# A change to a kernel

A Trainium2 kernel in Tile for eight cores. Each change is traced through the code before it is run; then its result is given, and at the end why.

## The inputs

From the reference program:

~~~python
kernel_name = 'mk_adaln_d1_jaxref_r8_7e01bd'
~~~

The reference program's inputs, by name, type and shape, before any split over the cores:

~~~text
L0_attn_x: bfloat16 [16, 256, 256]
L0_attn_w_qkv: bfloat16 [768, 256]
L0_attn_b_qkv: bfloat16 [768]
L0_attn_w_o: bfloat16 [256, 256]
L0_attn_b_o: bfloat16 [256]
L0_ffn_router_w: bfloat16 [8, 256]
L0_ffn_gate_w: bfloat16 [8, 512, 256]
L0_ffn_up_w: bfloat16 [8, 512, 256]
L0_ffn_down_w: bfloat16 [8, 256, 512]
L0_c: bfloat16 [16, 256]
L0_wmod: bfloat16 [256, 1536]
~~~

## The kernel

This version passes the check below. Parts that the changes do not touch are left out, as marked.

~~~python
from concourse import mybir
from concourse.kernels.custom_comms.operand import get_peer_info
from concourse.libnrt import PhysicalAddress
from concourse.replica_groups import logical_to_physical_core_id
from concourse.masks import make_identity, make_upper_triangular
BF = mybir.dt.bfloat16
F32 = mybir.dt.float32
I32 = mybir.dt.int32
EN = mybir.EngineType
ACT = mybir.ActivationFunctionType
ALU = mybir.AluOpType
X = mybir.AxisListType.X
P = 128
E = 8
def input_shard_spec():
    rows = ("core_a", "core_b", "hbm")
    return {"L0_attn_x": (rows, None, None), "L0_c": (rows, None)}
def kernel(tc, ins, outs):
    nc = tc.nc
    V, S, G, T, SY = nc.vector, nc.scalar, nc.gpsimd, nc.tensor, nc.sync
    x, c = ins["L0_attn_x"], ins["L0_c"]
    wqkv, bqkv = ins["L0_attn_w_qkv"], ins["L0_attn_b_qkv"]
# ... lines 23 to 31 left out
    ):
        def ps(tag, dt=F32):
            return pp.tile([P, 512 if dt == F32 else 1024], dt, name=f"ps{tag}" + ("" if dt == F32 else "h"), tag=tag, bufs={"A": 4, "B": 2, "C": 2}[tag])
        x_sb = cp.tile([P, 4, 256], BF, name="x_sb")
        xv = x[:, :, :].rearrange("b (n p) d -> p (b n) d", p=P)
        SY.dma_start(out=x_sb[:, 0:2, :], in_=xv[:, 0:2, :])
        cT = cp.tile([P, 2, 2], BF, name="cT")
        S.dma_start(out=cT[:].rearrange("p b k -> p (b k)"), in_=c[:, :].rearrange("b (k p) -> p (b k)", p=P), allow_slow_non_contiguous=True)
        wm = [cp.tile([P, 2, 512], BF, name=f"wm{i}") for i in range(3)]
        wmv = wmod[:, :].rearrange("(k p) m -> p k m", p=P)
        S.dma_start(out=wm[0][:], in_=wmv[:, :, 0:512])
        SY.dma_start(out=x_sb[:, 2:4, :], in_=xv[:, 2:4, :])
        S.preload_act_table(ACT.Silu)
        wT = cp.tile([P, 2, 768], BF, name="wT")
        SY.dma_start_transpose(out=wT[:], in_=wqkv[:, :])
        rows = cp.tile([8, P], BF, name="rows")
        G.dma_start(out=rows[0:6, :], in_=bqkv[:].rearrange("(n p) -> n p", p=P))
        G.dma_start(out=rows[6:8, :], in_=bo[:].rearrange("(n p) -> n p", p=P))
        rw_n = cp.tile([8, 256], BF, name="rw_n")
        SY.dma_start(out=rw_n[:], in_=rw[:, :])
        wo_n = cp.tile([P, 2, 256], BF, name="wo_n")
# ... lines 53 to 56 left out
        for e in range(E):
            for lst, nm, src, shp in ((gT, "g", gw, [P, 2, 512]), (uT, "u", uw, [P, 2, 512]), (dT, "d", dw, [P, 4, 256])):
                t = cp.tile(shp, BF, name=f"{nm}T{e}")
                SY.dma_start_transpose(out=t[:], in_=src[e])
                lst.append(t)
        dz = cp.tile([P, 512], BF, name="dz")
        V.memset(dz[:], 0.0)
        def warm(dst, n):
            for _ in range(n):
                T.matmul(dst, lhsT=dz[:, 0:P], rhs=dz[:, 0 : dst.free_size()], start=True, stop=True, skip_group_check=True)
        pz = ps("B")
        warm(pz[:], 7)
        mhalf = cp.tile([P, 4], F32, name="mhalf")
        V.memset(mhalf[:], -0.5)
        ident = cp.tile([P, P], BF, name="ident")
        make_identity(nc, ident[:])
        upper = cp.tile([P, P], BF, name="upper")
        make_upper_triangular(nc, upper[:])
        slot = cp.tile([P, 1], F32, name="slot")
        sl32 = cp.tile([P, 1], I32, name="sl32")
        G.iota(sl32[:], [[1, 1]], base=1, channel_multiplier=1)
        io32 = cp.tile([P, P], I32, name="io32")
        G.iota(io32[:], [[1, P]], base=1, channel_multiplier=0)
        vp = [cp.tile([P, 2, 16, 17], BF, name=f"vp{b}") for b in range(2)]
        for b in range(2):
            V.memset(vp[b][:, :, :, 16:17], 1.0)
        onesq = cp.tile([P, P], BF, name="onesq")
        iota1 = cp.tile([P, P], BF, name="iota1")
        tri = cp.tile([P, 8, 8], F32, name="tri")
        half = cp.tile([P, 2], F32, name="half")
        iv = ident[:].rearrange("p (j n r) -> p n j r", n=2, r=16)
        V.memset(tri[:], 0.0)
        mone = cp.tile([P, 1], F32, name="mone")
        V.memset(mone[:], -1.0)
        V.memset(onesq[:], 1.0)
        eps = cp.tile([P, 1], F32, name="eps")
        V.memset(eps[:], 1e-5)
        hm = cp.tile([P, 2, 4], F32, name="hm")
        def half_masks():
            for n in range(2):
                V.tensor_reduce(hm[:, n, :], iv[:, n], X, ALU.add)
            V.tensor_reduce(half[:], hm[:], X, ALU.add)
        for e in range(1, 8):
            V.memset(tri[:, e, 0:e], 1e-30)
        scf = cp.tile([P, 2, 2], F32, name="scf")
        sch = cp.tile([P, 2, 2], BF, name="sch")
        scl = cp.tile([P, 2, 2], BF, name="scl")
# ... lines 104 to 106 left out
        def mod_part(i, tag):
            pm = ps(tag)
            for m in range(4):
                for n, (k, sc) in enumerate(parts):
                    T.matmul(pm[:, 2 * m : 2 * m + 2], lhsT=wm[i][:, k, 128 * m : 128 * m + 128], rhs=sc[:, :, k], start=n == 0, stop=n == 3)
            return pm
        def mod_copy(i, pm):
            md = cp.tile([P, 2, 2, 2], F32, name=f"mod{i}")
            V.tensor_copy(md[:], pm[:, 0:8].rearrange("p (w k b) -> p w k b", w=2, k=2))
            return md[:, 0], md[:, 1]
        c1 = cp.tile([P, 2, 2], F32, name="c1")
        gab = cp.tile([P, 2, 2, 2], F32, name="gab")
        gaa = cp.tile([P, 2, 2, 2], F32, name="gaa")
        gas = cp.tile([P, 2, 2, 2], F32, name="gas")
        ga = gab[:, 0]
        bcol = cp.tile([P, 4, 2, 2], F32, name="bcol")
        brow = cp.tile([16, P], F32, name="brow")
        bdram = nc.dram_tensor("brow_dram", [16 * P], F32)
        ident32 = cp.tile([P, P], F32, name="ident32")
        bc = cp.tile([P, 4, 2, 256], F32, name="bc")
        def mod_rest(mod1, mod2):
            (ga_r, sb), (cb, gb_r) = mod1, mod2
            for i, src in enumerate((ga_r, gb_r)):
                V.scalar_tensor_tensor(gaa[:, i], src, -1.0, src, ALU.mult, ALU.max)
                V.tensor_scalar(gas[:, i], src, 0.0, 2.0, ALU.is_ge, ALU.mult)
            V.tensor_scalar(gaa[:], gaa[:], 0.25, None, ALU.max)
            V.scalar_tensor_tensor(gab[:], gas[:], -1.0, gaa[:], ALU.add, ALU.mult)
        def mod_cols(mod1, mod2):
            sb, cb = mod1[1], mod2[0]
            dst = [bcol[:, n].rearrange("p b k -> p k b") for n in range(4)]
            V.tensor_scalar(dst[0], cb, 1.0, None, ALU.add)
            V.tensor_copy(dst[1], sb)
            mod_rest(mod1, mod2)
            V.tensor_copy(dst[2], gab[:, 1])
            V.reciprocal(dst[3], gab[:, 1])
        def mod_rows():
            pr = ps("C")
            T.transpose(pr[0:16, 0:P], bcol[:].rearrange("p n b k -> p (n b k)"), ident32[:])
            V.tensor_copy(brow[:], pr[0:16, 0:P])
            scale_wo(0)
            G.dma_start(out=bdram[:].rearrange("(r p) -> r p", p=P), in_=brow[:])
            scale_wo(1)
            G.dma_start(out=bc[:].rearrange("p n b d -> p (n b d)"), in_=bdram[:].partition_broadcast(P))
        cols = cp.tile([P, 8], BF, name="cols")
        kb = cp.tile([P, 2], F32, name="kb")
        qb = cp.tile([P, 2], F32, name="qb")
        bog = cp.tile([P, 2, 2], BF, name="bog")
        rT = cp.tile([P, 2, 8], BF, name="rT")
        woT = [cp.tile([P, 2, 256], BF, name=f"woT{b}") for b in range(2)]
        def bias_columns():
            pt = ps("C", BF)
            T.transpose(pt[:, 0:8], rows[:], ident[0:8, 0:8])
            V.tensor_copy(cols[:], pt[:, 0:8])
            V.tensor_copy(qb[:], cols[:, 0:2])
            V.tensor_copy(kb[:], cols[:, 2:4])
        wogs = [cp.tile([P, 2, 256], BF, name=f"wog{b}") for b in range(2)]
        def scale_wo(b):
            for k in range(2):
                G.tensor_scalar(wogs[b][:, k, :], wo_n[:, k, :], ga[:, k, b : b + 1], None, ALU.mult)
        def out_weights_a(b):
            wog = wogs[b]
            pt = ps("C", BF)
            for t in range(2):
                for k in range(2):
                    T.transpose(pt[:, 256 * t + 128 * k : 256 * t + 128 * k + 128], wog[:, k, 128 * t : 128 * t + 128], ident[:])
            V.tensor_copy(woT[b][:], pt[:, 0:512].rearrange("p (t e) -> p t e", t=2))
        def out_weights_b():
            pb = ps("C")
# ... lines 175 to 178 left out
            bg = wp.tile([P, 2, 2], F32, name="bg")
            V.tensor_tensor(bg[:], ga, cols[:, 6:8].unsqueeze(2).to_broadcast([P, 2, 2]), ALU.mult)
            V.tensor_tensor(bog[:], bg[:], pb[:, 0:4].rearrange("p (m b) -> p m b", m=2), ALU.add)
            pr = ps("C", BF)
# ... lines 183 to 185 left out
        def rstd(mv, n, nm):
            rs = wp.tile([P, n], F32, name=f"rs{nm}")
            V.tensor_scalar(rs[:], mv[:, :, 1], 1e-5, None, ALU.add)
            G.tensor_tensor(rs[:], rs[:], mhalf[:, 0:n], ALU.pow)
            return rs
        hT = cp.tile([P, 2, 2, 256], BF, name="hT")
        mv1 = cp.tile([P, 4, 2], F32, name="mv1")
        hn1 = [cp.tile([P, 2, 256], BF, name=f"hn1{b}") for b in range(2)]
        rs1 = cp.tile([P, 4], F32, name="rs1")
        def norm1(b):
            st = wp.tile([P, 2, 6], F32, name="st1")
            two = slice(2 * b, 2 * b + 2)
            for i in range(2):
                V.bn_stats(st[:, i, :], x_sb[:, 2 * b + i, :])
            for i in range(2):
                V.bn_aggr(mv1[:, 2 * b + i, :], st[:, i, :])
            V.tensor_scalar(rs1[:, two], mv1[:, two, 1], 1e-5, None, ALU.add)
            G.tensor_tensor(rs1[:, two], rs1[:, two], mhalf[:, 0:2], ALU.pow)
        def center1(n):
            V.tensor_scalar(hn1[n // 2][:, n % 2, :], x_sb[:, n, :], mv1[:, n, 0:1], rs1[:, n : n + 1], ALU.subtract, ALU.mult)
        def modulate1(b):
            pts = [ps("C", BF) for k in range(2)]
            for k, pt in enumerate(pts):
                for i in range(2):
                    T.transpose(pt[:, 128 * i : 128 * i + 128], hn1[b][:, i, 128 * k : 128 * k + 128], ident[:])
            for k, pt in enumerate(pts):
                if b == 0 and k == 0:
                    S.activation(hT[:, k, b, :], pt[:, 0:256], ACT.Identity, bias=sa[:, k, b : b + 1], scale=c1[:, k, b : b + 1])
                else:
                    V.tensor_scalar(hT[:, k, b, :], pt[:, 0:256], c1[:, k, b : b + 1], sa[:, k, b : b + 1], ALU.mult, ALU.add)
        qT = cp.tile([P, 2, 2, 2, 256], BF, name="qT")
        kT = cp.tile([P, 2, 2, 256], BF, name="kT")
        def proj_qk(t, b, tags):
            pk = ps(tags[0])
            pq = ps(tags[1]) if len(tags) > 1 else pk
            o = 0 if len(tags) > 1 else 256
            for w, dst in ((1, pk[:, 0:256]), (0, pq[:, o : o + 256])):
                for k in range(2):
                    T.matmul(dst, lhsT=wT[:, k, 256 * w + 128 * t : 256 * w + 128 * t + 128], rhs=hT[:, k, b, :], start=k == 0, stop=k == 1)
            if len(tags) > 1:
                S.activation(kT[:, t, b, :], pk[:, 0:256], ACT.Identity, bias=kb[:, t : t + 1])
            else:
                V.tensor_scalar(kT[:, t, b, :], pk[:, 0:256], kb[:, t : t + 1], None, ALU.add)
            for n in range(2):
                V.tensor_scalar(qT[:, n, t, b, :], pq[:, o : o + 256], qb[:, t : t + 1], half[:, n : n + 1], ALU.add, ALU.mult)
        def proj_v(b):
            pv = ps("C")
            for i in range(2):
                for k in range(2):
                    T.matmul(pv[:, 256 * i : 256 * i + 256], lhsT=hT[:, k, b, 128 * i : 128 * i + 128], rhs=wT[:, k, 512:768], start=k == 0, stop=k == 1)
            V.tensor_copy(vp[b][:, :, :, 0:16], pv[:].rearrange("p (i h r) -> p i h r", i=2, r=16))
        class Group:
            pass
        order = [8 * t + 4 * jj + 2 * j + n for t in range(2) for jj in range(2) for n in range(2) for j in range(2)]
        def scores(G_):
            G_.p = {}
            for o in range(0, 16, 2):
                heads = order[o : o + 2]
                scs = [ps("A") for h in heads]
                for kt in range(2):
                    for h, sc in zip(heads, scs):
                        t, j, n = h // 8, h % 8 // 2, h % 2
                        r = slice(32 * j, 32 * j + 32)
                        T.matmul(sc[:, 256 * kt : 256 * kt + 256], lhsT=kT[r, t, G_.g, 128 * kt : 128 * kt + 128], rhs=qT[r, n, t, G_.g, :], start=True, stop=True)
                for h, sc in zip(heads, scs):
                    G_.p[h] = wp.tile([P, 2, 2, P], BF, name="pT", tag=f"pT{h}", bufs=1)
                    S.activation(G_.p[h][:], sc[:].rearrange("p (k i q) -> p k i q", i=2, k=2), ACT.Exp, scale=0.25)
                yield
        def weigh(G_):
            G_.po = [ps("B") for b in range(2)]
            yield
            for o in range(0, 16, 2):
                for h in order[o : o + 2]:
                    for i in range(2):
                        for kt in range(2):
                            T.matmul(G_.po[i][:, 17 * h : 17 * h + 17], lhsT=G_.p[h][:, kt, i, :], rhs=vp[G_.g][:, kt, h, :], start=kt == 0, stop=kt == 1, skip_group_check=True)
                yield
        def chain(G_, slow=False):
# ... lines 264 to 267 left out
            def inputs(tag, last):
                po = ps(tag)
                for i in range(2):
                    T.matmul(po[:, 256 * i : 256 * i + 256], lhsT=ident[:], rhs=x_sb[:, 2 * g + i, :], start=i == 0, stop=False, skip_group_check=True)
                for i in range(2):
                    for k in range(2):
                        o = 256 * i + 128 * k
                        T.matmul(po[:, o : o + 128], lhsT=bog[:, k, g : g + 1].to_broadcast([P, P]), rhs=ident[:], start=False, stop=last, skip_group_check=True)
                return po
            def flip(dst, src):
                pt = ps("C", BF)
                ptv = pt[:, 0:512].rearrange("p (k q) -> p k q", k=2)
                for i in range(2):
                    for k in range(2):
                        T.transpose(ptv[:, k, 128 * i : 128 * i + 128], src(i, k), ident[:])
                evac(dst[:], ptv)
            G_.x1 = cp.tile([P, 2, 256], F32, name=f"x1{sfx}")
            po = inputs("C", not ahead)
            if not ahead:
                S.copy(G_.x1[:], po[:].rearrange("p (i d) -> p i d", i=2))
            yield
            on = wp.tile([P, 2, 16, 16], BF, name="on")
            G_.rc = cp.tile([P, 2, 16], F32, name=f"rc{sfx}")
            povs = [po[:, 0:272].rearrange("p (h r) -> p h r", r=17) for po in G_.po]
            for b, pov in enumerate(povs):
                V.reciprocal(G_.rc[:, b, :], pov[:, :, 16])
            for b, pov in enumerate(povs):
                V.tensor_tensor(on[:, b], pov[:, :, 0:16], G_.rc[:, b, :].unsqueeze(2).to_broadcast([P, 16, 16]), ALU.mult)
            yield
            oT = wp.tile([P, 2, 256], BF, name="oT")
            flip(oT, lambda i, k: on[:, i, 8 * k : 8 * k + 8, :])
            yield
            if not ahead:
                po = ps("B")
            for i in range(2):
                for k in range(2):
                    T.matmul(po[:, 256 * i : 256 * i + 256], lhsT=oT[:, k, 128 * i : 128 * i + 128], rhs=woT[g][:, k, :], start=not ahead and i == 0 and k == 0, stop=k == 1, skip_group_check=True)
            x1 = po[:].rearrange("p (i d) -> p i d", i=2)
            yield
            st = wp.tile([P, 2, 6], F32, name="st")
            mv = wp.tile([P, 2, 2], F32, name="mv")
            if not ahead:
                V.tensor_tensor(G_.x1[:], G_.x1[:], x1, ALU.add)
                x1 = G_.x1[:]
            for i in range(2):
                V.bn_stats(st[:, i, :], x1[:, i, :])
            for i in range(2):
                V.bn_aggr(mv[:, i, :], st[:, i, :])
            rs = rstd(mv, 2, "f")
            G_.x1_copy = lambda: S.copy(G_.x1[:], x1)
            if slow:
                G_.x1_copy()
            hc = wp.tile([P, 2, 256], F32, name="hc")
            h2 = cp.tile([P, 2, 256], BF, name=f"h2{sfx}")
            def center():
                for i in range(2):
                    V.scalar_tensor_tensor(hc[:, i, :], x1[:, i, :], mv[:, i, 0:1], c1b[:, g, :], ALU.subtract, ALU.mult)
            if ahead:
                center()
            yield
            if not ahead:
                center()
            for i in range(2):
                V.scalar_tensor_tensor(h2[:, i, :], hc[:, i, :], rs[:, i : i + 1], sbb[:, g, :], ALU.mult, ALU.add)
            yield
            G_.h2T = h2T = wp.tile([P, 2, 256], BF, name="h2T")
            flip(h2T, lambda i, k: h2[:, i, 128 * k : 128 * k + 128])
            yield
            pl = ps("C")
            for i in range(2):
                for k in range(2):
                    T.matmul(pl[:, 8 * i : 8 * i + 8], lhsT=h2T[:, k, 128 * i : 128 * i + 128], rhs=rT[:, k, :], start=k == 0, stop=k == 1)
            lg = pl[:, 0:16].rearrange("p (i e) -> p i e", i=2)
            yield
            mx = wp.tile([P, 2], F32, name="mx")
            pe = wp.tile([P, 2, 8], F32, name="pe")
            z = wp.tile([P, 2], F32, name="z")
            z9 = wp.tile([P, 2], F32, name="z9")
            q = wp.tile([P, 2, 8, 8], F32, name="cmpq")
            sx = wp.tile([P, 2, 8], F32, name="sx")
            mask = cp.tile([P, 2, 8], BF, name=f"mask{sfx}")
            w = cp.tile([P, 2, 8], F32, name=f"w{sfx}")
            sl = wp.tile([P, 2, 8], F32, name="sl")
# ... lines 351 to 353 left out
            si = wp.tile([P, 2, 8], F32, name="si")
# ... lines 355 to 374 left out
            pc = ps("C")
# ... lines 376 to 378 left out
                warm(ps("A")[:, 0:256], 4)
            V.reciprocal(z[:], z[:])
            G_.pw = cp.tile([P, 2, 8, 2], F32, name=f"pw{g}")
# ... lines 382 to 384 left out
            sel = wp.tile([P, 2, E, P], BF, name="sel")
            G_.hg = cp.tile([P, 2, E, P], BF, name=f"hg{g}")
            yield
            def select(e2, eng=V, n=2):
                for i in range(2):
                    for e in range(e2, e2 + n):
                        eng.tensor_scalar(sel[:, i, e, :], iota1[:], G_.pos[:, i, e : e + 1], None, ALU.is_equal)
            def gather(e2, evac, n=2):
                pg = ps("C")
                m = 128 * n
                for k in range(2):
                    for i in range(2):
                        T.matmul(pg[:, m * k : m * k + m], lhsT=h2[:, i, 128 * k : 128 * k + 128], rhs=sel[:, i, e2 : e2 + n, :], start=i == 0, stop=i == 1)
                evac(G_.hg[:, :, e2 : e2 + n, :], pg[:, 0 : 2 * m].rearrange("p (k e s) -> p k e s", k=2, e=n))
# ... lines 399 to 419 left out
        def spread(G_):
            G_.selT = cp.tile([P, E, 2, P], BF, name=f"selT{G_.g}")
            pt = ps("C")
            T.transpose(pt[0:32, 0:P], G_.pw[:].rearrange("p n e i -> p (n e i)"), ident32[:])
            row = wp.tile([32, P], BF, name="pwrow")
            S.copy(row[:], pt[0:32, 0:P])
            dram = nc.dram_tensor(f"pw_dram{G_.g}", [2, 16 * P], BF)
            SY.dma_start(out=dram[:, :].rearrange("n (r p) -> (n r) p", p=P), in_=row[:])
            wide = cp.tile([P, 2, E, 2, P], BF, name=f"pww{G_.g}")
            wv = wide[:].rearrange("p n e i q -> p n (e i q)")
            for o in range(0, 16 * P, 8 * P):
                for n in range(2):
                    SY.dma_start(out=wv[:, n, o : o + 8 * P], in_=dram[n, o : o + 8 * P].partition_broadcast(P))
            yield
            for o in range(0, E, 2):
                V.scalar_tensor_tensor(G_.selT[:, o : o + 2], wide[:, 0, o : o + 2], slot[:], wide[:, 1, o : o + 2], ALU.is_equal, ALU.mult)
                yield
        def ffn(gs):
            todo = [(G_, e) for G_ in gs for e in range(E)]
            hs, ys = {}, {}
            def up(n):
                G_, e = todo[n]
                pgu = []
                for wt in (gT[e], uT[e]):
                    pg = ps("A")
                    for m in range(4):
                        for k in range(2):
                            T.matmul(pg[:, 128 * m : 128 * m + 128], lhsT=wt[:, k, 128 * m : 128 * m + 128], rhs=G_.hg[:, k, e, :], start=k == 0, stop=k == 1)
                    pgu.append(pg)
                return pgu
            def glu(n, pgu):
                sg = wp.tile([P, 512], BF, name="sg", bufs=3)
                hs[n] = wp.tile([P, 512], BF, name="hh", bufs=3)
                S.activation(sg[:], pgu[0][:], ACT.Silu)
                V.tensor_tensor(hs[n][:], sg[:], pgu[1][:], ALU.mult)
            def down(n):
                G_, e = todo[n]
                po = ps("A")
                for m in range(4):
                    T.matmul(po[:, 0:256], lhsT=hs[n][:, 128 * m : 128 * m + 128], rhs=dT[e][:, m, :], start=m == 0, stop=m == 3)
                ys[n] = wp.tile([P, 256], BF, name="y", bufs=8)
                S.copy(ys[n][:], po[:, 0:256])
            def scatter(n):
                G_, e = todo[n]
                if e == 0 and not G_.g:
                    G_.acc = ps("B")
                for i in range(2):
                    T.matmul(G_.acc[:, 256 * i : 256 * i + 256], lhsT=G_.selT[:, e, i, :], rhs=ys[n][:], start=e == 0 and i == 0 and not G_.g, stop=e == E - 1, skip_group_check=True)
                if e == E - 1:
                    G_.out = [cp.tile([P, 256], BF, name=f"mine{G_.g}{i}") for i in range(2)]
                    fo = wp.tile([P, 2, 256], F32, name="fo")
                    accv = G_.acc[:].rearrange("p (i d) -> p i d", i=2)
                    for i in range(2):
                        if G_.g:
                            V.tensor_tensor(G_.out[i][:], accv[:, i], gbb[:, G_.g], ALU.mult)
                        else:
                            V.tensor_tensor(fo[:, i], accv[:, i], gbb[:, G_.g], ALU.mult)
                            V.tensor_tensor(G_.out[i][:], fo[:, i], G_.x1[:, i], ALU.add)
            def scatters():
                for n in range(len(todo)):
                    scatter(n)
                    yield
            def experts():
                for n in range(len(todo) + 1):
                    if n < len(todo):
                        pgu = up(n)
                    yield
                    if n < len(todo):
                        glu(n, pgu)
                    yield
                    if n >= 1:
                        down(n - 1)
                    yield
            return experts(), scatters()
        flag = cp.tile([1, 16], F32, name="flag")
        flags = cp.tile([1, 8, 16], F32, name="flags")
        low = cp.tile([1, 1], F32, name="low")
        lowi = cp.tile([1, 1], I32, name="lowi")
        def guard(G_):
            ok = wp.tile([P, 2, 16], F32, name="ok")
            mn = wp.tile([P, 2], F32, name="mn")
            mb = wp.tile([P, 1], BF, name="mb")
            V.tensor_scalar(ok[:], G_.rc[:], 1e30, None, ALU.is_le)
            V.scalar_tensor_tensor(ok[:], G_.rc[:], 1e-30, ok[:], ALU.is_ge, ALU.mult)
            V.tensor_reduce(mn[:, 0:1], ok[:].rearrange("p i h -> p (i h)"), X, ALU.min)
            V.tensor_reduce(mn[:, 1:2], G_.pw[:, 0].rearrange("p e i -> p (e i)"), X, ALU.max)
            V.scalar_tensor_tensor(mb[:], mn[:, 1:2], 128.0, mn[:, 0:1], ALU.is_le, ALU.mult)
            yield
            pf = ps("C")
            T.matmul(pf[0:1, 0:1], lhsT=mb[:], rhs=onesq[:, 0:1], start=True, stop=True)
            V.tensor_copy(flag[:, 8 * G_.g : 8 * G_.g + 8], pf[0:1, 0:1].to_broadcast([1, 8]))
            yield
        def share():
            with tc.collective(replica_groups=[list(range(8))], shared_outs=[flags[:]], sems=1) as cc:
                (recv,) = cc.sems
                inc = cc.remote_dma_broadcast_einops(flags[:], flag[:], remote_sem=recv, repeat="R p f -> S p R f")
                cc.wait_inc(recv, inc, acquire=[flags[:]])
            yield
        def decide(gs):
            V.tensor_reduce(low[:], flags[:].rearrange("p r f -> p (r f)"), X, ALU.min)
            V.tensor_copy(lowi[:], low[:])
            v = nc.values_load(lowi[:], engines=[EN.PE, EN.Activation, EN.DVE, EN.Pool], min_val=0, max_val=128, skip_runtime_bounds_check_because="only compared with a constant")
            with tc.If(v < 128):
                for G_ in gs:
                    safe(G_)
                    send_again(G_)
        def safe(G_):
            F_ = Group()
            g = F_.g = G_.g
            F_.po = [ps("A") for b in range(2)]
            S.preload_act_table(ACT.Exp)
            for i in range(2):
                for h in range(16):
                    t, j, n = h // 8, h % 8 // 2, h % 2
                    r = slice(32 * j, 32 * j + 32)
                    sc = ps("A")
                    T.matmul(sc[:, 0:256], lhsT=qT[r, n, t, g, 128 * i : 128 * i + 128], rhs=kT[r, t, g, :], start=True, stop=True)
                    mx = wp.tile([P, 1], F32, name="smx")
                    V.tensor_reduce(mx[:], sc[:, 0:256], X, ALU.max)
                    V.tensor_scalar(mx[:], mx[:], -0.25, None, ALU.mult)
                    p_ = wp.tile([P, 256], BF, name="sp")
                    S.activation(p_[:], sc[:, 0:256], ACT.Exp, scale=0.25, bias=mx[:])
                    pt = ps("C", BF)
                    for kt in range(2):
                        T.transpose(pt[:, 128 * kt : 128 * kt + 128], p_[:, 128 * kt : 128 * kt + 128], ident[:])
                    pT = wp.tile([P, 256], BF, name="spT")
                    V.tensor_copy(pT[:], pt[:, 0:256])
                    for kt in range(2):
                        T.matmul(F_.po[i][:, 17 * h : 17 * h + 17], lhsT=pT[:, 128 * kt : 128 * kt + 128], rhs=vp[g][:, kt, h, :], start=kt == 0, stop=kt == 1, skip_group_check=True)
            ch = chain(F_, slow=True)
            for _ in range(10):
                next(ch)
            V.reciprocal(F_.z[:], F_.z[:])
            V.tensor_tensor(F_.w[:], F_.pe[:], F_.z[:].unsqueeze(2).to_broadcast([P, 2, 8]), ALU.mult)
            V.tensor_tensor(F_.w[:], F_.w[:], F_.mask[:], ALU.mult)
            acc = wp.tile([P, 2, 256], F32, name="fo")
            for e in range(E):
                hh = wp.tile([P, 4, 256], BF, name="shh", tag="hc")
                for m in range(4):
                    pg = ps("A")
                    for n, wt in enumerate((gT[e], uT[e])):
                        for k in range(2):
                            T.matmul(pg[:, 256 * n : 256 * n + 256], lhsT=wt[:, k, 128 * m : 128 * m + 128], rhs=F_.h2T[:, k, :], start=k == 0, stop=k == 1)
                    sg = wp.tile([P, 256], BF, name="ssg")
                    S.activation(sg[:], pg[:, 0:256], ACT.Silu)
                    V.tensor_tensor(hh[:, m, :], sg[:], pg[:, 256:512], ALU.mult)
                for i in range(2):
                    py = ps("A")
# ... lines 568 to 571 left out
                    else:
                        V.scalar_tensor_tensor(acc[:, i], py[:, 0:256], F_.w[:, i, e : e + 1], acc[:, i], ALU.mult, ALU.add)
            for i in range(2):
                V.tensor_tensor(acc[:, i], acc[:, i], gbb[:, g], ALU.mult)
                V.tensor_tensor(G_.out[i][:], acc[:, i], F_.x1[:, i], ALU.add)
        ov = out[:, :, :].rearrange("(r b) (i p) d -> b p r i d", r=8, p=P)
        def to_rank(arm, r, dst):
            base = arm.logical - arm.logical % 8
            src, to = (PhysicalAddress.from_phys(logical_to_physical_core_id(base + n), node_id=arm.node_id_4) for n in (r, dst))
            return get_peer_info(src, to)
        def send(G_):
            g = G_.g
            with tc.collective(replica_groups=[list(range(8))], shared_outs=[e[:] for e in G_.every], sems=2, alternate_barrier_sems=True) as cc:
                for arm in tc.SwitchCoreId(engines=[EN.Pool], n=128):
                    rank = arm.logical % 8
                    for i, every in enumerate(G_.every):
                        to = to_rank(arm, rank, 0)
                        cc.remote_dma(every[:, rank, :], G_.out[i][:], remote_sem=cc.sems[i], pid=to.peer_pid, routing_id=to.peer_routing_id, dma_engine_mask=to.peer_dma_mask)
                    if rank == 0:
                        inc = sum(to_rank(arm, r, 0).peer_dma_mask.bit_count() for r in range(8))
                        for i, every in enumerate(G_.every):
                            cc.wait_inc(cc.sems[i], inc, acquire=[every[:]])
            for i, every in enumerate(G_.every):
                eng = (SY, SY) if g == 0 else (SY, S)
                for h in range(2):
                    eng[h].dma_start(out=ov[g, :, 4 * h : 4 * h + 4, i], in_=every[:, 4 * h : 4 * h + 4, :])
            yield
        def send_again(G_):
            for i, every in enumerate(G_.every):
                with tc.collective(replica_groups=[list(range(8))], shared_outs=[every[:]], sems=1) as cc:
                    (recv,) = cc.sems
                    inc = cc.remote_dma_broadcast_einops(every[:], G_.out[i][:], remote_sem=recv, repeat="R p f -> S p R f")
                    cc.wait_inc(recv, inc, acquire=[every[:]])
                G.dma_start(out=ov[G_.g, :, :, i], in_=every[:])
        def consts():
            V.tensor_copy(iota1[:], io32[:])
            V.tensor_copy(slot[:], sl32[:])
        def weave(plan, **gens):
            done = dict.fromkeys(gens, -1)
            for word in plan.split():
                name, _, n = word.partition(".")
                for _ in range(int(n) - done[name] if n else 1):
                    next(gens[name])
                    done[name] += 1
        groups = [Group(), Group()]
        for g, G_ in enumerate(groups):
            G_.g = g
        norm1(0)
        V.tensor_copy(sch[:], scf[:])
        V.tensor_tensor(scl[:], scf[:], sch[:], ALU.subtract)
        half_masks()
        V.tensor_copy(ident32[:], ident[:])
        warm(pz[:, 0:256], 4)
        pm0 = mod_part(0, "A")
        for n in range(2):
# ... lines 627 to 634 left out
        def setup():
            proj_qk(1, 0, "B")
            yield
            norm1(1)
            for n in range(2, 4):
                center1(n)
            yield
            pm1, pm2 = mod_part(1, "C"), mod_part(2, "C")
            mod1, mod2 = mod_copy(1, pm1), mod_copy(2, pm2)
            mod_cols(mod1, mod2)
            yield
            mod_rows()
            yield
            proj_v(0)
            yield
            modulate1(1)
            yield
            proj_qk(0, 1, "C")
            yield
            proj_qk(1, 1, "C")
            yield
            proj_v(1)
            yield
            out_weights_a(0)
            yield
            out_weights_a(1)
            yield
            out_weights_b()
            consts()
            for G_ in groups:
                G_.every = [cp.tile([P, 8, 256], BF, name=f"every{G_.g}{i}") for i in range(2)]
                for every in G_.every:
                    G.memset(every[:], 0.0)
            yield
        def residual(G_):
            xg = wp.tile([P, 2, 256], F32, name="xg", tag="fo")
            parts_ = [wp.tile([P, 2, 256], BF, name=f"xg{n}", tag=f"pT{n}", bufs=1) for n in range(2)]
            G.tensor_tensor(xg[:], G_.x1[:], igb[:, G_.g].unsqueeze(1).to_broadcast([P, 2, 256]), ALU.mult)
            yield
            S.copy(parts_[0][:], xg[:])
            G.tensor_tensor(parts_[1][:], xg[:], parts_[0][:], ALU.subtract)
            yield
            G_.acc = ps("B")
            for n, xp in enumerate(parts_):
                T.matmul(G_.acc[:], lhsT=ident[:], rhs=xp[:].rearrange("p i d -> p (i d)"), start=n == 0, stop=False, skip_group_check=True)
            yield
        def load_silu():
            S.preload_act_table(ACT.Silu)
            yield
        def copy_x1(G_):
            G_.x1_copy()
            yield
        def keep_warm(dst):
            while True:
                warm(dst() if callable(dst) else dst, 1)
                yield
        experts, scatters = ffn(groups)
        c1b, sbb, gbb, igb = (bc[:, n] for n in range(4))
        weave(
            "A0.0 S.0 u u A0.1 S.1 u u A0.2 S.2 u A0.3 S.3 u S.4 A0.4 S.5 W0.0 w w S.6 A0.5 W0.2 w S.7 S.8 A0.6 W0.4 w S.9 S.10 A0.7 "
            "S.11 W0.5 w A1.0 K0.0 W0.7 W0.8 K0.1 W1.0 A1.1 A1.2 v v v K0.2 v A1.3 K0.3 v v W1.1 K1.0 A1.4 v W1.2 v v v K0.5 A1.5 "
            "W1.3 v v K0.6 C0 A1.6 v v W1.4 K0.7 v W1.5 K0.8 A1.7 L0 v v v v W1.6 v v v W1.7 W1.8 K0.11 B0.0 K0.13 F.0 K1.1 F.1 K0.14 "
            "K1.2 F.3 F.4 K1.3 F.5 K1.4 F.7 Q.0 K1.5 F.8 F.10 B0.2 K0.15 Q.1 F.11 K1.6 F.13 K1.8 K0.16 F.14 K1.9 F.16 F.17 F.18 K1.10 "
            "R.1 Q.2 F.19 F.20 K1.11 B0.4 F.22 B1.0 K1.12 F.23 R.3 K1.13 F.25 X.0 Y.0 K1.14 F.26 R.5 F.28 B1.2 F.29 R.6 F.31 X.1 Y.1 "
            "Z B1.4 F.32 R.7 O0 "
            "K1.15 F.34 F.35 R.8 K1.16 F.37 F.38 R.9 F.40 F.41 R.11 F.43 F.44 R.12 F.46 F.47 R.13 F.49 F.50 R.15 O1 ",
            A0=scores(groups[0]), A1=scores(groups[1]), W0=weigh(groups[0]), W1=weigh(groups[1]),
            K0=chain(groups[0]), K1=chain(groups[1]), F=experts, R=scatters, S=setup(), L0=load_silu(), C0=copy_x1(groups[0]), X=guard(groups[0]), Y=guard(groups[1]), Z=share(), O0=send(groups[0]), O1=send(groups[1]), B0=spread(groups[0]), B1=spread(groups[1]), Q=residual(groups[1]), u=keep_warm(pz[:, 0:240]), w=keep_warm(lambda: groups[0].po[1][:, 272:512]), v=keep_warm(lambda: groups[1].po[0][:, 272:512]),
        )
        decide(groups)
~~~

## The check

Each version is built for the chip and then run in the instruction-level simulator with its race detector on. The run must end, and the outputs must be finite and agree with the reference within bounds. A version can fail by a data race, a semaphore race, a deadlock, NaN or inf, wrong values, a read of memory that it has not written, or a refusal by the build. The simulator fills memory that was never written with NaN and refuses most reads of bytes that still belong to an earlier tile. Tile gives a tile its slot at its first write; tiles of one tag take their slots in the order in which the code first writes them, while other ready work may be reordered; a deadlock over slots is found when the kernel is built.

## Change 1, to the kernel above

~~~diff
--- before.py
+++ after.py
@@ -239,26 +239,29 @@
         order = [8 * t + 4 * jj + 2 * j + n for t in range(2) for jj in range(2) for n in range(2) for j in range(2)]
         def scores(G_):
             G_.p = {}
-            for o in range(0, 16, 2):
-                heads = order[o : o + 2]
-                scs = [ps("A") for h in heads]
+            for a in range(8):
+                b, heads = a // 4, order[4 * (a % 4) : 4 * (a % 4) + 4]
+                scs = [ps("A") for j in range(2)]
                 for kt in range(2):
-                    for h, sc in zip(heads, scs):
+                    for m, h in enumerate(heads):
                         t, j, n = h // 8, h % 8 // 2, h % 2
                         r = slice(32 * j, 32 * j + 32)
-                        T.matmul(sc[:, 256 * kt : 256 * kt + 256], lhsT=kT[r, t, G_.g, 128 * kt : 128 * kt + 128], rhs=qT[r, n, t, G_.g, :], start=True, stop=True)
-                for h, sc in zip(heads, scs):
-                    G_.p[h] = wp.tile([P, 2, 2, P], BF, name="pT", tag=f"pT{h}", bufs=1)
-                    S.activation(G_.p[h][:], sc[:].rearrange("p (k i q) -> p k i q", i=2, k=2), ACT.Exp, scale=0.25)
+                        o = 256 * (m // 2) + 128 * kt
+                        T.matmul(scs[m % 2][:, o : o + 128], lhsT=kT[r, t, b, 128 * kt : 128 * kt + 128], rhs=qT[r, n, t, b, 128 * G_.g : 128 * G_.g + 128], start=True, stop=True)
+                for j, sc in enumerate(scs):
+                    p_ = wp.tile([P, 2, 2, P], BF, name="pT", tag=f"pT{2 * a + j}", bufs=1)
+                    S.activation(p_[:], sc[:].rearrange("p (m k q) -> p m k q", m=2, k=2), ACT.Exp, scale=0.25)
+                    for m in range(2):
+                        G_.p[b, heads[2 * m + j]] = p_[:, m]
                 yield
         def weigh(G_):
             G_.po = [ps("B") for b in range(2)]
             yield
-            for o in range(0, 16, 2):
-                for h in order[o : o + 2]:
-                    for i in range(2):
-                        for kt in range(2):
-                            T.matmul(G_.po[i][:, 17 * h : 17 * h + 17], lhsT=G_.p[h][:, kt, i, :], rhs=vp[G_.g][:, kt, h, :], start=kt == 0, stop=kt == 1, skip_group_check=True)
+            for a in range(8):
+                b = a // 4
+                for h in order[4 * (a % 4) : 4 * (a % 4) + 4]:
+                    for kt in range(2):
+                        T.matmul(G_.po[b][:, 17 * h : 17 * h + 17], lhsT=G_.p[b, h][:, kt, :], rhs=vp[b][:, kt, h, :], start=kt == 0, stop=kt == 1, skip_group_check=True)
                 yield
         def chain(G_, slow=False):
             g = G_.g
@@ -268,19 +271,12 @@
             def inputs(tag, last):
                 po = ps(tag)
                 for i in range(2):
-                    T.matmul(po[:, 256 * i : 256 * i + 256], lhsT=ident[:], rhs=x_sb[:, 2 * g + i, :], start=i == 0, stop=False, skip_group_check=True)
+                    T.matmul(po[:, 256 * i : 256 * i + 256], lhsT=ident[:], rhs=x_sb[:, 2 * i + g, :], start=i == 0, stop=False, skip_group_check=True)
                 for i in range(2):
                     for k in range(2):
                         o = 256 * i + 128 * k
-                        T.matmul(po[:, o : o + 128], lhsT=bog[:, k, g : g + 1].to_broadcast([P, P]), rhs=ident[:], start=False, stop=last, skip_group_check=True)
+                        T.matmul(po[:, o : o + 128], lhsT=bog[:, k, i : i + 1].to_broadcast([P, P]), rhs=ident[:], start=False, stop=last, skip_group_check=True)
                 return po
-            def flip(dst, src):
-                pt = ps("C", BF)
-                ptv = pt[:, 0:512].rearrange("p (k q) -> p k q", k=2)
-                for i in range(2):
-                    for k in range(2):
-                        T.transpose(ptv[:, k, 128 * i : 128 * i + 128], src(i, k), ident[:])
-                evac(dst[:], ptv)
             G_.x1 = cp.tile([P, 2, 256], F32, name=f"x1{sfx}")
             po = inputs("C", not ahead)
             if not ahead:
@@ -288,55 +284,68 @@
             yield
             on = wp.tile([P, 2, 16, 16], BF, name="on")
             G_.rc = cp.tile([P, 2, 16], F32, name=f"rc{sfx}")
-            povs = [po[:, 0:272].rearrange("p (h r) -> p h r", r=17) for po in G_.po]
-            for b, pov in enumerate(povs):
-                V.reciprocal(G_.rc[:, b, :], pov[:, :, 16])
-            for b, pov in enumerate(povs):
-                V.tensor_tensor(on[:, b], pov[:, :, 0:16], G_.rc[:, b, :].unsqueeze(2).to_broadcast([P, 16, 16]), ALU.mult)
-            yield
-            oT = wp.tile([P, 2, 256], BF, name="oT")
-            flip(oT, lambda i, k: on[:, i, 8 * k : 8 * k + 8, :])
+            oT = wp.tile([P, 2, 2, P], BF, name="oT")
+            G_.h2T = h2T = wp.tile([P, 2, 2, P], BF, name="h2T")
+            hc = wp.tile([P, 2, 256], F32, name="hc")
+            h2 = cp.tile([P, 2, 256], BF, name=f"h2{sfx}")
+            st = wp.tile([P, 2, 6], F32, name="st")
+            mv = wp.tile([P, 2, 2], F32, name="mv")
+            rs = [None, None]
+            x1 = po[:].rearrange("p (i d) -> p i d", i=2) if ahead else G_.x1[:]
+            def heads(i):
+                pov = G_.po[i][:, 0:272].rearrange("p (h r) -> p h r", r=17)
+                V.reciprocal(G_.rc[:, i, :], pov[:, :, 16])
+                V.tensor_tensor(on[:, i], pov[:, :, 0:16], G_.rc[:, i, :].unsqueeze(2).to_broadcast([P, 16, 16]), ALU.mult)
+            def flip(dst, src):
+                pt = ps("C", BF)
+                for k in range(2):
+                    T.transpose(pt[:, 128 * k : 128 * k + 128], src(k), ident[:])
+                evac(dst, pt[:, 0:256].rearrange("p (k q) -> p k q", k=2))
+            def project(i):
+                for k in range(2):
+                    T.matmul(po[:, 256 * i : 256 * i + 256], lhsT=oT[:, i, k, :], rhs=woT[i][:, k, :], start=not ahead and i == 0 and k == 0, stop=k == 1, skip_group_check=True)
+            def stats(i):
+                if not ahead:
+                    V.tensor_tensor(G_.x1[:, i], G_.x1[:, i], po[:, 256 * i : 256 * i + 256], ALU.add)
+                V.bn_stats(st[:, i, :], x1[:, i, :])
+                V.bn_aggr(mv[:, i, :], st[:, i, :])
+                rs[i] = rstd(mv[:, i : i + 1, :], 1, f"f{i}")
+            def modulate(i):
+                V.scalar_tensor_tensor(hc[:, i, :], x1[:, i, :], mv[:, i, 0:1], c1b[:, i, :], ALU.subtract, ALU.mult)
+                V.scalar_tensor_tensor(h2[:, i, :], hc[:, i, :], rs[i][:], sbb[:, i, :], ALU.mult, ALU.add)
+            heads(0)
+            yield
+            flip(oT[:, 0], lambda k: on[:, 0, 8 * k : 8 * k + 8, :])
             yield
             if not ahead:
                 po = ps("B")
-            for i in range(2):
-                for k in range(2):
-                    T.matmul(po[:, 256 * i : 256 * i + 256], lhsT=oT[:, k, 128 * i : 128 * i + 128], rhs=woT[g][:, k, :], start=not ahead and i == 0 and k == 0, stop=k == 1, skip_group_check=True)
-            x1 = po[:].rearrange("p (i d) -> p i d", i=2)
-            yield
-            st = wp.tile([P, 2, 6], F32, name="st")
-            mv = wp.tile([P, 2, 2], F32, name="mv")
-            if not ahead:
-                V.tensor_tensor(G_.x1[:], G_.x1[:], x1, ALU.add)
-                x1 = G_.x1[:]
-            for i in range(2):
-                V.bn_stats(st[:, i, :], x1[:, i, :])
-            for i in range(2):
-                V.bn_aggr(mv[:, i, :], st[:, i, :])
-            rs = rstd(mv, 2, "f")
+            project(0)
+            yield
+            stats(0)
+            yield
+            heads(1)
+            yield
+            flip(oT[:, 1], lambda k: on[:, 1, 8 * k : 8 * k + 8, :])
+            yield
+            project(1)
+            yield
+            modulate(0)
+            yield
+            stats(1)
             G_.x1_copy = lambda: S.copy(G_.x1[:], x1)
             if slow:
                 G_.x1_copy()
-            hc = wp.tile([P, 2, 256], F32, name="hc")
-            h2 = cp.tile([P, 2, 256], BF, name=f"h2{sfx}")
-            def center():
-                for i in range(2):
-                    V.scalar_tensor_tensor(hc[:, i, :], x1[:, i, :], mv[:, i, 0:1], c1b[:, g, :], ALU.subtract, ALU.mult)
-            if ahead:
-                center()
-            yield
-            if not ahead:
-                center()
-            for i in range(2):
-                V.scalar_tensor_tensor(h2[:, i, :], hc[:, i, :], rs[:, i : i + 1], sbb[:, g, :], ALU.mult, ALU.add)
-            yield
-            G_.h2T = h2T = wp.tile([P, 2, 256], BF, name="h2T")
-            flip(h2T, lambda i, k: h2[:, i, 128 * k : 128 * k + 128])
+            yield
+            flip(h2T[:, 0], lambda k: h2[:, 0, 128 * k : 128 * k + 128])
+            yield
+            modulate(1)
+            yield
+            flip(h2T[:, 1], lambda k: h2[:, 1, 128 * k : 128 * k + 128])
             yield
             pl = ps("C")
             for i in range(2):
                 for k in range(2):
-                    T.matmul(pl[:, 8 * i : 8 * i + 8], lhsT=h2T[:, k, 128 * i : 128 * i + 128], rhs=rT[:, k, :], start=k == 0, stop=k == 1)
+                    T.matmul(pl[:, 8 * i : 8 * i + 8], lhsT=h2T[:, i, k, :], rhs=rT[:, k, :], start=k == 0, stop=k == 1)
             lg = pl[:, 0:16].rearrange("p (i e) -> p i e", i=2)
             yield
             mx = wp.tile([P, 2], F32, name="mx")
@@ -471,9 +480,9 @@
                     accv = G_.acc[:].rearrange("p (i d) -> p i d", i=2)
                     for i in range(2):
                         if G_.g:
-                            V.tensor_tensor(G_.out[i][:], accv[:, i], gbb[:, G_.g], ALU.mult)
+                            V.tensor_tensor(G_.out[i][:], accv[:, i], gbb[:, i], ALU.mult)
                         else:
-                            V.tensor_tensor(fo[:, i], accv[:, i], gbb[:, G_.g], ALU.mult)
+                            V.tensor_tensor(fo[:, i], accv[:, i], gbb[:, i], ALU.mult)
                             V.tensor_tensor(G_.out[i][:], fo[:, i], G_.x1[:, i], ALU.add)
             def scatters():
                 for n in range(len(todo)):
@@ -528,12 +537,12 @@
             g = F_.g = G_.g
             F_.po = [ps("A") for b in range(2)]
             S.preload_act_table(ACT.Exp)
-            for i in range(2):
+            for b in range(2):
                 for h in range(16):
                     t, j, n = h // 8, h % 8 // 2, h % 2
                     r = slice(32 * j, 32 * j + 32)
                     sc = ps("A")
-                    T.matmul(sc[:, 0:256], lhsT=qT[r, n, t, g, 128 * i : 128 * i + 128], rhs=kT[r, t, g, :], start=True, stop=True)
+                    T.matmul(sc[:, 0:256], lhsT=qT[r, n, t, b, 128 * g : 128 * g + 128], rhs=kT[r, t, b, :], start=True, stop=True)
                     mx = wp.tile([P, 1], F32, name="smx")
                     V.tensor_reduce(mx[:], sc[:, 0:256], X, ALU.max)
                     V.tensor_scalar(mx[:], mx[:], -0.25, None, ALU.mult)
@@ -545,9 +554,9 @@
                     pT = wp.tile([P, 256], BF, name="spT")
                     V.tensor_copy(pT[:], pt[:, 0:256])
                     for kt in range(2):
-                        T.matmul(F_.po[i][:, 17 * h : 17 * h + 17], lhsT=pT[:, 128 * kt : 128 * kt + 128], rhs=vp[g][:, kt, h, :], start=kt == 0, stop=kt == 1, skip_group_check=True)
+                        T.matmul(F_.po[b][:, 17 * h : 17 * h + 17], lhsT=pT[:, 128 * kt : 128 * kt + 128], rhs=vp[b][:, kt, h, :], start=kt == 0, stop=kt == 1, skip_group_check=True)
             ch = chain(F_, slow=True)
-            for _ in range(10):
+            for _ in range(16):
                 next(ch)
             V.reciprocal(F_.z[:], F_.z[:])
             V.tensor_tensor(F_.w[:], F_.pe[:], F_.z[:].unsqueeze(2).to_broadcast([P, 2, 8]), ALU.mult)
@@ -559,7 +568,7 @@
                     pg = ps("A")
                     for n, wt in enumerate((gT[e], uT[e])):
                         for k in range(2):
-                            T.matmul(pg[:, 256 * n : 256 * n + 256], lhsT=wt[:, k, 128 * m : 128 * m + 128], rhs=F_.h2T[:, k, :], start=k == 0, stop=k == 1)
+                            T.matmul(pg[:, 256 * n : 256 * n + 256], lhsT=wt[:, k, 128 * m : 128 * m + 128], rhs=F_.h2T[:, :, k, :], start=k == 0, stop=k == 1)
                     sg = wp.tile([P, 256], BF, name="ssg")
                     S.activation(sg[:], pg[:, 0:256], ACT.Silu)
                     V.tensor_tensor(hh[:, m, :], sg[:], pg[:, 256:512], ALU.mult)
@@ -572,9 +581,9 @@
                     else:
                         V.scalar_tensor_tensor(acc[:, i], py[:, 0:256], F_.w[:, i, e : e + 1], acc[:, i], ALU.mult, ALU.add)
             for i in range(2):
-                V.tensor_tensor(acc[:, i], acc[:, i], gbb[:, g], ALU.mult)
+                V.tensor_tensor(acc[:, i], acc[:, i], gbb[:, i], ALU.mult)
                 V.tensor_tensor(G_.out[i][:], acc[:, i], F_.x1[:, i], ALU.add)
-        ov = out[:, :, :].rearrange("(r b) (i p) d -> b p r i d", r=8, p=P)
+        ov = out[:, :, :].rearrange("(r b) (g p) d -> g p r b d", r=8, p=P)
         def to_rank(arm, r, dst):
             base = arm.logical - arm.logical % 8
             src, to = (PhysicalAddress.from_phys(logical_to_physical_core_id(base + n), node_id=arm.node_id_4) for n in (r, dst))
@@ -620,6 +629,7 @@
         V.tensor_copy(sch[:], scf[:])
         V.tensor_tensor(scl[:], scf[:], sch[:], ALU.subtract)
         half_masks()
+        norm1(1)
         V.tensor_copy(ident32[:], ident[:])
         warm(pz[:, 0:256], 4)
         pm0 = mod_part(0, "A")
@@ -635,9 +645,9 @@
         def setup():
             proj_qk(1, 0, "B")
             yield
-            norm1(1)
             for n in range(2, 4):
                 center1(n)
+            modulate1(1)
             yield
             pm1, pm2 = mod_part(1, "C"), mod_part(2, "C")
             mod1, mod2 = mod_copy(1, pm1), mod_copy(2, pm2)
@@ -645,13 +655,11 @@
             yield
             mod_rows()
             yield
+            proj_qk(0, 1, "C")
+            yield
+            proj_qk(1, 1, "C")
+            yield
             proj_v(0)
-            yield
-            modulate1(1)
-            yield
-            proj_qk(0, 1, "C")
-            yield
-            proj_qk(1, 1, "C")
             yield
             proj_v(1)
             yield
@@ -669,7 +677,7 @@
         def residual(G_):
             xg = wp.tile([P, 2, 256], F32, name="xg", tag="fo")
             parts_ = [wp.tile([P, 2, 256], BF, name=f"xg{n}", tag=f"pT{n}", bufs=1) for n in range(2)]
-            G.tensor_tensor(xg[:], G_.x1[:], igb[:, G_.g].unsqueeze(1).to_broadcast([P, 2, 256]), ALU.mult)
+            G.tensor_tensor(xg[:], G_.x1[:], igb, ALU.mult)
             yield
             S.copy(parts_[0][:], xg[:])
             G.tensor_tensor(parts_[1][:], xg[:], parts_[0][:], ALU.subtract)
@@ -691,14 +699,14 @@
         experts, scatters = ffn(groups)
         c1b, sbb, gbb, igb = (bc[:, n] for n in range(4))
         weave(
-            "A0.0 S.0 u u A0.1 S.1 u u A0.2 S.2 u A0.3 S.3 u S.4 A0.4 S.5 W0.0 w w S.6 A0.5 W0.2 w S.7 S.8 A0.6 W0.4 w S.9 S.10 A0.7 "
-            "S.11 W0.5 w A1.0 K0.0 W0.7 W0.8 K0.1 W1.0 A1.1 A1.2 v v v K0.2 v A1.3 K0.3 v v W1.1 K1.0 A1.4 v W1.2 v v v K0.5 A1.5 "
-            "W1.3 v v K0.6 C0 A1.6 v v W1.4 K0.7 v W1.5 K0.8 A1.7 L0 v v v v W1.6 v v v W1.7 W1.8 K0.11 B0.0 K0.13 F.0 K1.1 F.1 K0.14 "
-            "K1.2 F.3 F.4 K1.3 F.5 K1.4 F.7 Q.0 K1.5 F.8 F.10 B0.2 K0.15 Q.1 F.11 K1.6 F.13 K1.8 K0.16 F.14 K1.9 F.16 F.17 F.18 K1.10 "
-            "R.1 Q.2 F.19 F.20 K1.11 B0.4 F.22 B1.0 K1.12 F.23 R.3 K1.13 F.25 X.0 Y.0 K1.14 F.26 R.5 F.28 B1.2 F.29 R.6 F.31 X.1 Y.1 "
-            "Z B1.4 F.32 R.7 O0 "
+            "A0.0 S.0 u u A0.1 S.1 u u A0.2 S.2 u A0.3 S.3 u S.4 A0.4 u S.5 S.6 A0.5 W0.0 w S.7 W0.2 A0.6 w W0.3 S.8 W0.4 S.9 A0.7 "
+            "S.10 W0.5 K0.0 K0.1 w K0.2 A1.0 W0.6 K0.3 K0.4 W0.7 w W0.8 K0.5 W1.0 A1.1 v K0.6 v v K0.7 K0.8 A1.2 v v W1.1 K0.9 K0.10 "
+            "A1.3 v v W1.2 K0.11 K1.0 A1.4 v v K0.12 W1.3 v v K0.13 C0 A1.5 W1.4 K1.1 v K0.14 K1.2 A1.6 v W1.5 K0.15 K1.3 v A1.7 L0 "
+            "W1.6 K1.4 v v W1.7 W1.8 K0.17 B0.0 K0.19 F.0 K1.5 F.1 K0.20 K1.6 F.3 F.4 K1.7 F.5 K1.9 F.7 Q.0 K1.11 F.8 F.10 B0.2 K0.21 "
+            "Q.1 F.11 K1.12 F.13 K1.14 K0.22 F.14 K1.15 F.16 F.17 F.18 K1.16 R.1 Q.2 F.19 F.20 K1.17 B0.4 F.22 B1.0 K1.18 F.23 R.3 "
+            "K1.19 F.25 X.0 Y.0 K1.20 F.26 R.5 F.28 B1.2 F.29 R.6 F.31 X.1 Y.1 Z B1.4 F.32 R.7 O0 "
             "K1.15 F.34 F.35 R.8 K1.16 F.37 F.38 R.9 F.40 F.41 R.11 F.43 F.44 R.12 F.46 F.47 R.13 F.49 F.50 R.15 O1 ",
             A0=scores(groups[0]), A1=scores(groups[1]), W0=weigh(groups[0]), W1=weigh(groups[1]),
-            K0=chain(groups[0]), K1=chain(groups[1]), F=experts, R=scatters, S=setup(), L0=load_silu(), C0=copy_x1(groups[0]), X=guard(groups[0]), Y=guard(groups[1]), Z=share(), O0=send(groups[0]), O1=send(groups[1]), B0=spread(groups[0]), B1=spread(groups[1]), Q=residual(groups[1]), u=keep_warm(pz[:, 0:240]), w=keep_warm(lambda: groups[0].po[1][:, 272:512]), v=keep_warm(lambda: groups[1].po[0][:, 272:512]),
+            K0=chain(groups[0]), K1=chain(groups[1]), F=experts, R=scatters, S=setup(), L0=load_silu(), C0=copy_x1(groups[0]), X=guard(groups[0]), Y=guard(groups[1]), Z=share(), O0=send(groups[0]), O1=send(groups[1]), B0=spread(groups[0]), B1=spread(groups[1]), Q=residual(groups[1]), u=keep_warm(pz[:, 0:240]), w=keep_warm(lambda: groups[0].po[1][:, 272:512]), v=keep_warm(lambda: groups[1].po[1][:, 272:512]),
         )
         decide(groups)
~~~

### Trace

**1. Hunks, in order.**
- `scores`: eight trips `a`, two tag-A banks each, now over `(b, four heads)` and one row half `G_.g`; tags `pT{2*a+j}`, dictionary key `(b, h)`.
- `weigh`: eight trips, `po[b]`, `vp[b]`.
- `chain`: `x_sb[:, 2*i+g]`, `bog` column `i`; the shared steps become per-`i` steps; `oT` and `h2T` become `[P,2,2,P]`.
- `scatter`, `safe` and `residual`: `gbb[:, i]`, the whole `igb`, 16 steps instead of 10, a 3-D `h2T` operand.
- `ov`: row half first.
- `norm1(1)` moves early, `modulate1(1)` into setup step 1, `proj_v(0)` after the projections.
- `weave`: a new plan, with its last line unchanged; `v` warms `po[1]`.

**2. Do the score banks mix row tiles?** For `a=0` the heads are 0, 2, 1, 3, with `j` = 0, 1, 0, 1. The write goes to `scs[m % 2]`, so each bank sees one `j`. Middle trip `a=4`: `b=1` with the same heads. Last trip `a=7`: heads 12, 14, 13, 15, with `j` = 2, 3, 2, 3. The Trainium skill's PSUM page warns of different row tiles writing one bank × quadrant; `m % 2` keeps them apart. Columns `256*(m//2)+128*kt` reach 512 exactly. The reader `p_[:, m]` is stored under `heads[2*m+j]`, which matches.

**3. Are q, k and v written before their use?** New setup steps: 0 qk(1,0), 1 center and modulate, 2 mod, 3 rows, 4 qk(0,1), 5 qk(1,1), 6 v(0), 7 v(1), 8 and 9 out weights, 10 the rest. `A0.4` (b=1, t=0) follows `S.4`; `A0.6` (t=1) follows `S.5`. `W0.1`, run by `W0.2`, follows `S.6`; `W0.5`, the first with `vp[1]`, follows `S.7` and `S.10`. `S.10` is the eleventh and last step. All are ordered.

**4. Can the `pT` slots deadlock?** `A1.0` rewrites `pT0` and `pT1`, whose readers are in `W0.1`; `W0.5` stands before `A1.0`. `A1.1` follows `W0.8`. `A1.7` rewrites `pT14` and `pT15`, read in `W0.8`. This closes.

**5. Tag B, two banks.** `pz` is last warmed before `W0.0`. Group 0's `po[0]` is last read in `K0.1`, and `po[1]` in `K0.5`; `W1.0` comes after `K0.5`. Group 1's `po[0]` is complete at `W1.4` and read at `K1.1`, after which `K1.3` takes its bank for `po = ps("B")`. The new `v` on `po[1]` avoids the released bank, and `K1.5` follows `W1.8`. A warm matmul has `start=True`, which clears bits over the whole bank, but each head's pair starts and ends consecutively in code, before the next warm, and the data remain. No fault here.

**6. Tag C.** Group 0's `C0` is called in the plan, so its `po` is the `x1` that lives from `K0.0` to `C0`. `C0` comes after `K0.13`. The flips and `pl` take one C bank at a time, so the other suffices. `K1.0` at that time takes a bank and copies it out at once. Whether `ahead` holds for group 0 is set in left-out lines; the call of `C0` fits it.

**7. New operands.** `rstd(mv[:, i:i+1, :], 1, ...)` gives `mv[:, :, 1]` of shape `[P,1]`, equal to `rs`. `igb` is `[P,2,256]`, equal to `xg`. `F_.h2T[:, :, k, :]` has 2×128 = 256 moving columns for a 256-column output. `ov[g, :, 4h:4h+4, i]` is `[P,4,256]`. GpSimd operands remain in SBUF. Nothing illegal is seen.

**8. Chain step numbers.** Old: 0 inputs, 1 heads, 2 flip, 3 project, 4 stats, 5 modulate, 6 flip, 7 `pl`. New: 0 inputs, 1 heads(0), 2 flip, 3 project(0), 4 stats(0), 5 heads(1), 6 flip, 7 project(1), 8 modulate(0), 9 stats(1), 10 flip, 11 modulate(1), 12 flip, 13 `pl`. The shift is 6, which agrees with `range(10)` becoming `range(16)` in `safe`. The old plan ended both chains at 16, so the new last step is 22.

**9. Does the plan reach step 22 for both groups?** Group 0: `K0.19`, `K0.20`, `K0.21`, `K0.22`; yes. Group 1: `K1.18`, `K1.19`, `K1.20`, then the unchanged line `K1.15 F.34 F.35 R.8 K1.16 ...`. `weave` runs `range(int(n) - done[name] if n else 1)`. With `done["K1"] = 20`, `K1.15` gives `range(-5)` and `K1.16` gives `range(-4)`, both empty. Steps 21 and 22 of group 1, old 15 and 16, never run, and no later word advances K1.

**10. What is in those steps?** The chain's tail is left out, but its helpers `select` and `gather` are printed, and `gather` is the printed writer of `G_.hg[:, :, e2 : e2 + n, :]`. The consumer fixes the likely split. Expert step `F.3n` is `up(n)`, and group 1 begins at `n=8`, `F.24`. In the old plan `K1.13` precedes `F.24`, `K1.14` precedes `F.27` and `F.30`, `K1.15` precedes `F.33` (e=3), and `K1.16` precedes `F.36` (e=4). Group 0 has the same pattern: `K0.13` before `F.0`, `K0.14` before `F.3`, `K0.15` before `F.12`, and `K0.16` before `F.15`. These are pairs of experts gathered just ahead of use, so the last two steps carry the later experts.

**11. Consequence.** `F.36` runs `up(12)`, whose matmul reads `rhs=G_.hg[:, k, 4, :]` of group 1; `F.45` reads e=7. `G_.hg` is a fresh `cp` tile, `hg1`, with its own name and no other printed writer. Parts of it are written by the earlier gathers, so the tile has its slot, but the last experts' columns stay unwritten. The simulator holds NaN there. Were it not stopped at the read, NaN would pass through Silu and `down` into `G_.acc` and the output.

**12. Safe path.** `safe` runs 16 steps of its own chain and does not fill `hg` for the main path; it also comes after the experts. It closes nothing here.

**13. Weighing.** The slot, bank and producer orders of the regrouping hold. The stale final plan line drops the last two chain steps of group 1 on every schedule. The forecast is a read of never-written `hg1` columns by the expert matmuls; the same fault reported as NaN is the next possibility. What remains open is the left-out chain tail, should those steps hold nothing needed.

Verdict before the run: it reads memory that it has not written, or goes out of bounds (chance of passing: 5 in 100).

### Result

The version read memory that it had not written, or went out of bounds.

~~~text
concourse.bass_interp.WorkerFailure: Worker process crashed during simulation: 1 (exit code 1), 2 (exit code 1), 3 (exit code 1), 4 (exit code 1), 5 (exit code 1), 6 (exit code 1), 7 (exit code 1), 8 (exit code 1)
Worker 1 raised RuntimeError: Attempt to read data for sbuf tensor hg1_1296 (id: 195) accessed memory that's uninitialized
(The other workers' errors are in this exception's `raised`, and on stderr.)
~~~

## Trying a fix

Steps 9 to 11 found it: the message names `hg1_1296`, the `hg1` tile of group 1. After `K1.20`, the unchanged words `K1.15` and `K1.16` advance nothing. The repair supplies them as `K1.21` and `K1.22`; no other plan word printed keeps an unshifted chain number.

~~~diff
--- before.py
+++ after.py
@@ -706,5 +706,5 @@
             "Q.1 F.11 K1.12 F.13 K1.14 K0.22 F.14 K1.15 F.16 F.17 F.18 K1.16 R.1 Q.2 F.19 F.20 K1.17 B0.4 F.22 B1.0 K1.18 F.23 R.3 "
             "K1.19 F.25 X.0 Y.0 K1.20 F.26 R.5 F.28 B1.2 F.29 R.6 F.31 X.1 Y.1 Z B1.4 F.32 R.7 O0 "
-            "K1.15 F.34 F.35 R.8 K1.16 F.37 F.38 R.9 F.40 F.41 R.11 F.43 F.44 R.12 F.46 F.47 R.13 F.49 F.50 R.15 O1 ",
+            "K1.21 F.34 F.35 R.8 K1.22 F.37 F.38 R.9 F.40 F.41 R.11 F.43 F.44 R.12 F.46 F.47 R.13 F.49 F.50 R.15 O1 ",
             A0=scores(groups[0]), A1=scores(groups[1]), W0=weigh(groups[0]), W1=weigh(groups[1]),
             K0=chain(groups[0]), K1=chain(groups[1]), F=experts, R=scatters, S=setup(), L0=load_silu(), C0=copy_x1(groups[0]), X=guard(groups[0]), Y=guard(groups[1]), Z=share(), O0=send(groups[0]), O1=send(groups[1]), B0=spread(groups[0]), B1=spread(groups[1]), Q=residual(groups[1]), u=keep_warm(pz[:, 0:240]), w=keep_warm(lambda: groups[0].po[1][:, 272:512]), v=keep_warm(lambda: groups[1].po[1][:, 272:512]),
~~~

Each chain gained six steps, so `K1.21` and `K1.22` are the old steps 15 and 16, at their old places before `F.34` and `F.37`. The later columns of `hg1` are then likely gathered before `up(12)` reads them. No tile name is added to the printed code, but the restored steps likely take tag C banks again. A numerical slip or a race in the regrouping, hidden so far by the crash, is the remaining risk; the recount of slots and indices shows none. Chance of passing: 88 in 100.

The patched version passed the check.

The run confirms that the message on `hg1` is gone and that no second fault that the check can find was hidden behind it; the patched version was not run on a chip. The patch cures the fault: the two dropped steps are traced again, at the two places where the old plan had them, and the regrouping is given up nowhere. Which experts' columns those steps gather rests on left-out lines, and the forecast says likely of it.

## Why change 1 failed

`weave` takes an absolute step number and advances by `int(n) - done[name]`, so a number already passed is an empty range and raises nothing. The last plan line was safe before the change because its two K1 words were then the next steps of a chain that the plan ended at 16. On a chip the failing version would multiply whatever bytes SBUF held there and add the result to the output (not run): the writes are absent from the program itself, so this is no mere checker objection.

The trace in hindsight. The forecast was right. Step 9 decided it: both empty ranges recount correctly from `done["K1"] = 20`.

Step 5 holds on a recount: the last `u` stands before `W0.0`, `heads(1)` reads `po[1]` in chain step 5, and `W1.0` follows `K0.5`. Step 8's shift of six holds too, and the repair rests on it.

Steps 10 and 11 rested on the left-out tail of `chain`, and the split by experts was inferred from the plan's rhythm; the result confirms unwritten bytes in `hg1`, not that split. Step 6 rested on left-out lines for `ahead`; the patched version shows that the slots build and run.

To carry over. When a generator gains or loses steps, recount every plan word that names its step by absolute number, down to the last line, and check that the counter reaches each step before the work that needs it; here a stale smaller number became an empty range without any error.
